# A change to a kernel

A Trainium2 kernel in raw Bass. Each change is traced through the code before it is run; then its result is given, and at the end why.

## The inputs

From the reference program:

~~~python
kernel_name = 'mk_xattn_ffn_d1_seqx_r4_1ec210'
~~~

The reference program's inputs, by name, type and shape:

~~~text
x: float32 [4, 512, 512]
ctx_512: float32 [4, 1601, 128]
L0_xattn_Wq: float32 [2048, 512]
L0_xattn_w_kc_q: float32 [16, 128, 384]
L0_xattn_w_kc_kv: float32 [16, 128, 128]
L0_xattn_W_qr: float32 [16, 384, 64]
L0_xattn_W_kr: float32 [16, 128, 64]
L0_xattn_Wo: float32 [512, 2048]
L0_ffn_router_w: float32 [512, 8]
L0_ffn_router_b: float32 [8]
L0_ffn_expert_w: float32 [8, 512, 512]
L0_ffn_expert_b: float32 [8, 512]
L0_ffn_proj_w: float32 [512, 512]
L0_ffn_proj_b: float32 [512]
L0_ffn_norm_w: float32 [512]
~~~

## The kernel

This version passes the check below. Parts that the changes do not touch are left out, as marked.

~~~python
from contextlib import ExitStack
import numpy as np
import concourse.bass as bass
from concourse import mybir
F32 = mybir.dt.float32
F32R = mybir.dt.float32r
U32 = mybir.dt.uint32
I32 = mybir.dt.int32
ACT = mybir.ActivationFunctionType
ALU = mybir.AluOpType
AX = mybir.AxisListType
P = 128
B, S, D = 4, 512, 512
L, C = 1601, 128
H, K, CQ, R = 16, 128, 384, 64
E = 8
LT = (L + P - 1) // P
LR = L - (LT - 1) * P
ST = S // P
KD = D // P
QT = CQ // P
CH = 402
CHUNKS = [(c * CH, min(CH, L + 1 - c * CH), min(CH, L - c * CH)) for c in range(4)]
GROUPS = [range(4 * g, min(4 * g + 4, LT)) for g in range(4)]
HW = S // 2
NT = B * ST
LN_EPS, RMS_EPS = 1e-5, 1e-6
WK = D + 2 * CQ
LK = L + 1
OUT_STAGE = (2, 2, 3, 3)
EARLY = {"ew": [P, E * KD, D], "pb": [P, D], "rw_in": [P, KD, E], "rb": [P, E], "iota": [P, P], "ids": [P, NT],
         "x8": [P, 8, D]}
# ... lines 33 to 38 stand in the diff
    def has(self, d):
        return self.h is None or 0 <= self.h + d < H
def heads_of(eng, b, step, first=True, last=True):
    n0 = b * H
    for h in range(H + 1):
# ... lines 44 to 49 left out
def build(nc, x, kv, w_first, w_keys, w_fold, router_w, router_b, expert_w, expert_b, proj_w,
          proj_b, norm_w, rope_q, rope_k, iota, out):
    with ExitStack() as ctx:
        sem = lambda name: ctx.enter_context(nc.semaphore(name))
        x1_dram = nc.dram_tensor("x1_scratch", (P, NT, D), F32).ap()
        fold_o = nc.dram_tensor("wo_scratch", (H, P, D), F32).ap()
        x1_stored = sem("x1_stored")
        with ExitStack() as mem:
            early = {name: mem.enter_context(nc.sbuf_tensor("early_" + name, shape, F32))
                     for name, shape in EARLY.items()}
        everyone = lambda v: v.rearrange("(a n) -> a n", a=1).broadcast_to([P, v.shape[0]])
        expert_inputs = [(early["x8"][:], x1_dram[:, 0:8, :]), (early["rw_in"][:], router_w),
                         (early["iota"][:], iota[:, 0:P]), (early["ids"][:], iota[:, P:P + NT]),
                         (early["rb"][:], everyone(router_b)), (early["pb"][:], everyone(proj_b))]
# ... lines 64 to 76 stand in the diff
    sb = lambda name, shape, dt=F32: mem.enter_context(nc.sbuf_tensor(name, shape, dt))
    pair = lambda name, shape: (sb(name + "_hi", shape, F32R), sb(name + "_lo", shape, F32R))
    over = lambda stack, name, shape: stack.enter_context(nc.sbuf_tensor(name, shape, F32))
    with ExitStack() as shared:
        kv_in = over(shared, "kv_in", [P, LT, C])
        trig_k = over(shared, "trig_k", [P, 2, LT, C // 2])
    xnT = pair("xnT", [P, KD, S])
    wq_hi = sb("wq_hi", [P, D], F32R)
    with ExitStack() as shared:
        wq_in = over(shared, "wq_in", [P, D])
# ... lines 87 to 95 left out
    with ExitStack() as shared:
        x_next = over(shared, "x_next", [P, ST, D])
        stats = over(shared, "stats", [P, ST, 6])
        mv = over(shared, "mv", [P, ST, 2])
        var, std, rstd = (over(shared, name, [P, ST]) for name in ("var", "std", "rstd"))
    with ExitStack() as shared:
        straight = over(shared, "straight", [P, QT, S])
# ... lines 103 to 106 left out
    with ExitStack() as shared:
        xn = [over(shared, f"xn{p}", [P, D]) for p in (0, 1)]
# ... lines 109 to 111 left out
    kr = [[sb(f"kr{two}_{p}", [P, LK], F32R) for p in (0, 1)] for two in (0, 1)]
# ... lines 113 to 124 left out
    with ExitStack() as shared:
        kv_r, kv_t = over(shared, "kv_r", [P, LT, C]), over(shared, "kv_t", [P, LT, C])
    eT = [pair(f"eT{f}", [P, LT, HW]) for f in (0, 1)]
    psum = lambda name, shape: mem.enter_context(nc.psum_tensor(name, shape, F32))
# ... lines 129 to 132 left out
    tables_in, kv_loaded, x_in = sem("tables_in"), sem("kv_loaded"), sem("x_in")
    rotary_in = sem("rotary_in")
    x1_loaded, wk_loaded, fold_loaded = sem("x1_loaded"), sem("wk_loaded"), sem("fold_loaded")
    made_o, copied_o, o_stored = sem("made_o"), sem("copied_o"), sem("o_stored")
    wk_hi, wk_lo = sem("wk_hi"), sem("wk_lo")
    kr_ready, kr_hi, kr_lo = sem("kr_ready"), sem("kr_hi"), sem("kr_lo")
    first_kr_hi, first_kr_lo = sem("first_kr_hi"), sem("first_kr_lo")
    a_placed, b_placed = sem("a_placed"), sem("b_placed")
    wq_loaded, wr_loaded, wo_loaded = sem("wq_loaded"), sem("wr_loaded"), sem("wo_loaded")
    ident_zero, ident_ready, pad_ready = sem("ident_zero"), sem("ident_ready"), sem("pad_ready")
    stat_made, var_ready, eps_added, std_ready, rstd_ready, xn_ready = (sem("stat_made"), sem("var_ready"),
        sem("eps_added"), sem("std_ready"), sem("rstd_ready"), sem("xn_ready"))
    kv_mult, kv_roped, kv_hi, kv_lo = sem("kv_mult"), sem("kv_roped"), sem("kv_hi"), sem("kv_lo")
    pro_turned, pro_hi, pro_lo = sem("pro_turned"), sem("pro_hi"), sem("pro_lo")
    wq_hi, wq_lo, wo_hi, wo_lo = sem("wq_hi"), sem("wq_lo"), sem("wo_hi"), sem("wo_lo")
    wr_hi, wr_lo = sem("wr_hi"), sem("wr_lo")
    scores_ready, max_part, nmax_ready = sem("scores_ready"), sem("max_part"), sem("nmax_ready")
    exp_done, sum_done, recip_done = sem("exp_done"), sem("sum_done"), sem("recip_done")
    e_turned, e_hi, e_lo = sem("e_turned"), sem("e_hi"), sem("e_lo")
    pv_done, ctx_hi, ctx_lo = sem("pv_done"), sem("ctx_hi"), sem("ctx_lo")
    qa_ready, qa_hi, qa_lo = sem("qa_ready"), sem("qa_hi"), sem("qa_lo")
    qb_ready, rope_mult, rope_sum = sem("qb_ready"), sem("rope_mult"), sem("rope_sum")
    rope_hi, rope_lo = sem("rope_hi"), sem("rope_lo")
    qc_ready, qc_hi, qc_lo = sem("qc_ready"), sem("qc_hi"), sem("qc_lo")
    op_ready, op_done = sem("op_ready"), sem("op_done")
    f32 = lambda ap: ap.bitcast(F32)
    with nc.Block() as block:
        @block.sync
        def _(sp):
# ... lines 162 to 171 left out
            def load_residual(b, first):
                if not first:
                    sp.wait_ge(x1_stored, b * 16)
# ... lines 175 to 197 left out
            def place_keys(n, two, p, i):
                lo, width, _ = CHUNKS[2 * p + i]
# ... lines 200 to 253 left out
        def _(pool):
# ... lines 255 to 269 left out
            def rope(n, m):
                pool.wait_ge(rope_mult, n * 3 + max(2, m + 1))
                nc.gpsimd.tensor_tensor(straight[:, m, :], straight[:, m, :], turned_q[:, m, :], ALU.add).then_inc(rope_sum, 1)
# ... lines 273 to 305 left out
        def _(pe):
# ... lines 307 to 310 left out
            def keys(n, p, c, bank):
                if c == 0:
                    pe.wait_ge(wk_lo, n + 1)
                lo, width, _ = CHUNKS[c]
                split_product(bank[:, 0:width], [w[:] for w in wk[p]], [k[:, lo:lo + width] for k in kvT],
                              True, True).then_inc(kr_ready, 1)
            def keys_between(at, i):
# ... lines 318 to 322 left out
                lo, width, _ = CHUNKS[2 * at.p + i]
# ... lines 324 to 349 left out
            def scores(at, t, c):
                lo, width, _ = CHUNKS[c]
# ... lines 352 to 364 left out
            def turn(n, h, t, g, added=None):
                if g < 3:
                    last_key = min((GROUPS[g][-1] + 1) * P, L)
                    pe.wait_ge(exp_done, n * 16 + (4 * t + -(-last_key // CH)))
                if not (h == 0 and t == 0 and g < 2):
                    pe.wait_ge(e_lo, n * 16 + (4 * t + g - 1))
                if added is not None:
                    pe.wait_ge(op_done, added)
                for i, lt in enumerate(GROUPS[g]):
                    rows = min(P, L - lt * P)
                    mm = nc.tensor.transpose(turn_bank[g % 2][0:rows, i, :], e32[:, lt * P:lt * P + rows], ident[:])
                mm.then_inc(e_turned, 1)
# ... lines 377 to 381 left out
            def context(n, half, part, first=False):
                out = ctx_bank[:, half * HW:(half + 1) * HW]
                if part == 0:
                    pe.wait_ge(e_lo, n * 16 + (8 * half + 8))
                    if not first:
                        pe.wait_ge(ctx_lo, n * 2 + half)
                kp, ep = ((0, 0), (0, 1), (1, 0))[part]
                for lt in range(LT):
                    rows = min(P, L - lt * P)
                    mm = nc.tensor.matmul(out, kvl[kp][0:rows, lt, :], eT[half][ep][0:rows, lt, :],
# ... lines 392 to 412 left out
            def head(at):
                n = at.n
                here, before, after, later = at.has(0), at.has(-1), at.has(1), at.has(2)
                def score(t, c):
                    if here:
                        scores(at, t, c)
                def turned(t, g):
                    if here:
                        turn(n, at.h, t, g, outputs_before(n, t + 1, g, before))
                def turned_before(g):
                    if before:
                        turn(n - 1, None, ST - 1, g, outputs_before(n, 0, g, at.has(-2)))
# ... lines 425 to 445 left out
                if at.fold and here and before:
# ... lines 447 to 475 left out
                if here:
# ... lines 477 to 484 left out
                if here:
# ... lines 486 to 538 left out
        def _(act):
            def hi(out, in_):
                return nc.scalar.activation(out, in_, ACT.Copy)
# ... lines 542 to 544 left out
            def turn_hi(n, h, t, g):
                act.wait_ge(e_turned, n * 16 + (4 * t + g + 1))
                half, k = t // 2, len(GROUPS[g])
                rows = P if g < 3 else LR
                if g == 0 and t % 2 == 0 and h != 0:
                    act.wait_ge(pv_done, n * 2 + (half - 1))
                hi(eT[half][0][0:rows, 4 * g:4 * g + k, (t % 2) * P:(t % 2 + 1) * P], turn_bank[g % 2][0:rows, 0:k, :]).then_inc(e_hi, 1)
# ... lines 552 to 559 left out
            def first_keys_hi(n, two, c, bank):
                act.wait_ge(kr_ready, n * 2 + (c + 1))
                lo, width, _ = CHUNKS[c]
# ... lines 563 to 578 left out
            def context_hi(n, half):
                act.wait_ge(pv_done, n * 2 + (half + 1))
                cols = slice(half * HW, (half + 1) * HW)
                hi(ctxT[0][:, cols], ctx_bank[:, cols]).then_inc(ctx_hi, 1)
            def head(at):
                n = at.n
                here, before, after, later = at.has(0), at.has(-1), at.has(1), at.has(2)
                def turned(t, g):
                    if here:
# ... lines 588 to 591 left out
                def exps(t):
                    if here:
# ... lines 594 to 596 left out
                        for c, (lo, _, width) in enumerate(CHUNKS):
# ... lines 598 to 666 left out
            def batch(b, first, last):
# ... lines 668 to 672 left out
                if not first:
                    act.wait_ge(op_done, n0 * 4)
                    act.dma_start(x1_dram[:, bass.ds(b * ST - ST, ST), :], x1[:]).then_inc(x1_stored, 16)
# ... lines 676 to 702 left out
            act.dma_start(x1_dram[:, B * ST - ST:B * ST, :], x1[:]).then_inc(x1_stored, 16)
        @block.vector
        def _(dve):
# ... lines 706 to 717 left out
            def turn_lo(n, t, g):
                dve.wait_ge(e_hi, n * 16 + (4 * t + g + 1))
                half, k = t // 2, len(GROUPS[g])
                rows = P if g < 3 else LR
                cols = slice((t % 2) * P, (t % 2 + 1) * P)
                low(eT[half][1][0:rows, 4 * g:4 * g + k, cols], turn_bank[g % 2][0:rows, 0:k, :],
                    eT[half][0][0:rows, 4 * g:4 * g + k, cols]).then_inc(e_lo, 1)
            def reciprocal(n, p):
                dve.wait_ge(exp_done, n * 16 + 16)
                nc.vector.tensor_reduce(rsum[:], sums[:, p], AX.X, ALU.add).then_inc(sum_done, 1)
                dve.wait_ge(sum_done, n + 1)
                nc.vector.reciprocal(recip[:, p], rsum[:]).then_inc(recip_done, 1)
            def first_keys_lo(n, b, two, c, bank):
                lo, width, _ = CHUNKS[c]
# ... lines 732 to 749 left out
            def context_lo(n, half):
                dve.wait_ge(ctx_hi, n * 2 + (half + 1))
                cols = slice(half * HW, (half + 1) * HW)
                low(ctxT[1][:, cols], ctx_bank[:, cols], ctxT[0][:, cols]).then_inc(ctx_lo, 1)
            def add_output(n, p, j, first):
# ... lines 755 to 760 left out
                nc.vector.scalar_tensor_tensor(x1[:, j, :], out, recip[:, p, j:j + 1], x1[:, j, :],
                                               ALU.mult, ALU.add).then_inc(op_done, 1)
            def norm_stats(b):
# ... lines 764 to 771 left out
                nc.vector.tensor_scalar(var[:], mv[:, :, 1], LN_EPS, None, ALU.add).then_inc(eps_added, 1)
# ... lines 773 to 793 left out
            def rope_keys_sums(b):
                dve.wait_ge(kv_mult, b * 3 + 3)
                nc.vector.tensor_tensor(kv_r[:, :, 0:hc], kv_r[:, :, 0:hc], kv_t[:, :, 0:hc], ALU.subtract).then_inc(kv_roped, 1)
                nc.vector.tensor_tensor(kv_r[:, :, hc:C], kv_r[:, :, hc:C], kv_t[:, :, hc:C], ALU.add).then_inc(kv_roped, 1)
            def head(at):
                n = at.n
                here, before, after, later = at.has(0), at.has(-1), at.has(1), at.has(2)
                def maximum(t, c):
                    if here:
                        dve.wait_ge(scores_ready, n * 16 + (4 * t + c + 1))
                        nc.vector.tensor_reduce(mx[:, c:c + 1], score_bank[:, c, 0:CHUNKS[c][2]], AX.X, ALU.max).then_inc(max_part, 1)
                def shift(t):
                    if here:
                        dve.wait_ge(max_part, n * 16 + (4 * t + 4))
                        nc.vector.tensor_reduce(nmax[:, at.p, t:t + 1], mx[:], AX.X, ALU.max, negate=True).then_inc(nmax_ready, 1)
                def turned(t, g):
                    if here:
# ... lines 811 to 902 left out
            def first_rope(n, m):
                dve.wait_ge(rope_mult, n * 3 + max(2, m + 1))
                nc.vector.tensor_tensor(straight[:, m, :], straight[:, m, :], turned_q[:, m, :], ALU.add).then_inc(rope_sum, 1)
# ... lines 906 to 937 left out
            dve.wait_ge(ident_ready, 1)
            pad_keys()
            norm_stats(0)
            norm(0, 0)
# ... lines 942 to 948 stand in the diff
    z_dram = nc.dram_tensor("z_scratch", (NT * P, D), F32).ap()
    h_dram = nc.dram_tensor("h_scratch", (TILES * P, D), F32).ap()
    ew_lo = sb("ew_lo", [P, E * KD, D], F32R)
    for name, shape in list(EARLY.items())[1:-1]:
# ... lines 953 to 965 stand in the diff
        pw_in = over(whole, "pw_in", [P, KD, D])
    pw_lo = sb("pw_lo", [P, KD, D], F32R)
    pw = (sb("pw_hi", [P, KD, D], F32R), pw_lo)
    whole_weights = lambda e: pw_in[:] if e == E else early["ew"][:, e * KD:(e + 1) * KD, :]
    split_weights = lambda e: tuple(w[:] for w in pw) if e == E else tuple(w[:, e * KD:(e + 1) * KD, :] for w in ew)
# ... lines 971 to 990 stand in the diff
        ("top1", "top2", "best", "gap", "ratio", "den", "w1", "w2"))
    rev, share, tiles_of, first_tile = (sb("r_" + name, [P, E]) for name in ("rev", "share", "tiles_of", "first_tile"))
    pos, lane_of, tile_of = (sb("r_" + name, [P, 2 * NT]) for name in ("pos", "lane_of", "tile_of"))
    tile_sum = sb("r_tile_sum", [P, TAU])
    expert_of = sb("r_expert_of", [P, TAU], I32)
    place_of = sb("r_place_of", [P, 2 * NT], U32)
    token_of = sb("r_token_of", [P, TAU], U32)
    spare = sb("r_spare", [P, 1])
    ss, ms, rms, rrms = (sb("y_" + name, [P, NT]) for name in ("ss", "ms", "rms", "rrms"))
    psum = lambda name, shape: mem.enter_context(nc.psum_tensor(name, shape, F32))
    hid_bank = [psum(f"hid_bank{i}", [P, D]) for i in range(4)]
    z_bank = [psum(f"z_bank{i}", [P, KD, P]) for i in (0, 1)]
    logit_bank, count_bank = psum("logit_bank", [P, NT, 2 * E]), psum("count_bank", [P, 512])
# ... lines 1004 to 1068 stand in the diff
            for i in range(3):
                sp.wait_ge(s[f"out_stored{i}"], 16 * len(range(i, NT, 3)))
        @block.gpsimd
        def _(pool):
            nc.gpsimd.memset(ident[:], 0.0).then_inc(s["tables_set"], 1)
            pool.wait_ge(s["tables_set"], 1)
            nc.gpsimd.affine_select(out=ident[:], in_=ident[:], compare_op=ALU.not_equal, fill=1.0, base=0,
                                    pattern=[[-1, P]], channel_multiplier=1).then_inc(s["tables_ready"], 1)
            nc.gpsimd.memset(ones[:], 1.0).then_inc(s["tables_set"], 1)
            pool.wait_ge(s["tables_set"], 2)
            nc.gpsimd.affine_select(out=earlier[:], in_=ones[:], compare_op=ALU.is_gt, fill=0.0, base=0,
# ... lines 1080 to 1131 stand in the diff
                nc.tensor.matmul(out_ap, w[0], xx[0], start=first, stop=False)
                nc.tensor.matmul(out_ap, w[0], xx[1], start=False, stop=False)
                return nc.tensor.matmul(out_ap, w[1], xx[0], start=False, stop=last)
            def turn(bank, src, done):
                for k in range(KD):
                    mm = nc.tensor.transpose(bank[:, k, :], src[:, k * P:(k + 1) * P], ident[:])
                mm.then_inc(done, 1)
# ... lines 1139 to 1142 left out
            def turn_z(n):
                pe.wait_ge(s["z_ready"], n + 1)
                if n >= 2:
                    pe.wait_ge(s["z_lo"], n - 1)
                turn(z_bank[n % 2], tile_at(n), s["z_turned"])
            def route(n):
                pe.wait_ge(s["z_lo"], n + 1)
                hi, lo = zT[n % 2]
                for k in range(KD):
                    nc.tensor.matmul(logit_bank[:, n, :], hi[:, k, :], rw[:, k].rearrange("p a e -> p (a e)"),
                                     start=k == 0, stop=False)
                    mm = nc.tensor.matmul(logit_bank[:, n, 0:E], lo[:, k, :], rw[:, k, 0, :],
                                          start=False, stop=k == KD - 1)
                mm.then_inc(s["routed"], 1)
# ... lines 1157 to 1164 left out
            pe.wait_ge(s["chosen"], 1)
            nc.tensor.matmul(before_bank, earlier[:], whole(either), start=True, stop=True)
            nc.tensor.matmul(total_bank, ones[:], whole(either), start=True, stop=True).then_inc(s["counted"], 1)
            for c in range(2 * NT // 4):
                pe.wait_ge(s["here_ready"], c + 1)
                for i in range(4):
                    j = 4 * c + i
                    mm = nc.tensor.matmul(token_bank, here[c % 2][:, i, :], token[:, j // NT, j % NT, :],
                                          start=j == 0, stop=j == 2 * NT - 1)
                mm.then_inc(s["here_used"], 1)
            def turn_rows(t):
# ... lines 1176 to 1178 left out
                turn(z_bank[t % 2], zin[t % 4], s["t_turned"])
            def hidden(t):
                e = pe.value_load(expert_of[0:1, t:t + 1], min_val=0, max_val=E - 1)
# ... lines 1182 to 1184 left out
                own = [w[:].rearrange("p (e k) d -> p e k d", e=E)[:, bass.ds(e, 1)].rearrange("p a k d -> p (a k) d") for w in ew]
                over_width(hid_bank[t % 4][:], zT[t % 2], lambda k: [w[:, k, :] for w in own], s["hid_ready"])
            pe.wait_ge(s["tiles_ready"], 1)
            pe.wait_ge(s["w_lo_dve"], len(OWN))
            pe.wait_ge(s["w_lo_pool"], E - len(OWN))
            turn_rows(0)
            for t in range(TILES):
                if t + 1 < TILES:
                    turn_rows(t + 1)
                hidden(t)
            def turn_comb(n):
# ... lines 1196 to 1202 stand in the diff
                    pe.wait_ge(s["y_ready"], n - 1)
                over_width(hid_bank[n % 2][:], zT[n % 2], lambda k: [t[:, k, :] for t in pw], s["projected"])
            pe.wait_ge(s["pw_lo"], 1)
            pe.wait_ge(s["hid_added"], TILES)
# ... lines 1207 to 1212 left out
        def _(act):
            def hi(out_ap, in_):
                return nc.scalar.activation(out_ap, in_, ACT.Copy)
            def z_root(g):
                act.wait_ge(s["z_var"], g + 1)
                four = slice(4 * g, 4 * g + 4)
                nc.scalar.activation(std[:, four], var[:, four], ACT.Sqrt).then_inc(s["z_std"], 1)
            def z_norm(n):
                act.wait_ge(s["z_bias"], n // 4 + 1)
                nc.scalar.activation(tile_at(n), tile_at(n), ACT.Identity, bias=shift[:, n:n + 1],
                                     scale=rstd[:, n:n + 1]).then_inc(s["z_ready"], 1)
            def z_high(n):
                act.wait_ge(s["z_turned"], n + 1)
                if n >= 2:
                    act.wait_ge(s["routed"], n - 1)
                hi(zT[n % 2][0][:], z_bank[n % 2][:]).then_inc(s["z_hi"], 1)
            def weights_high(e):
                act.wait_ge(weights_in[e], 16)
                hi(split_weights(e)[0], whole_weights(e)).then_inc(s["w_hi"], 1)
            act.wait_ge(experts_in, EARLY_DMAS)
# ... lines 1233 to 1237 left out
            for g in range(4):
                for i in range(4):
# ... lines 1240 to 1242 left out
                    if i == 1:
                        weights_high(SPLIT[2 * g])
                if g < 2:
                    z_root(g + 2)
                weights_high(SPLIT[2 * g + 1])
            act.wait_ge(s["gap_ready"], 1)
            nc.scalar.activation(ratio[:], gap[:], ACT.Exp).then_inc(s["ratio_ready"], 1)
            def rows_high(t):
# ... lines 1251 to 1253 left out
                hi(zT[t % 2][0][:], z_bank[t % 2][:]).then_inc(s["t_hi"], 1)
# ... lines 1255 to 1258 left out
            for t in range(TILES + 1):
                if t + 1 < TILES:
                    rows_high(t + 1)
                if t >= 1:
                    silu(t - 1)
                if t == 2:
# ... lines 1265 to 1272 stand in the diff
                    act.wait_ge(s["projected"], n - 1)
                hi(zT[n % 2][0][:], z_bank[n % 2][:]).then_inc(s["c_hi"], 1)
            def square(n):
                act.wait_ge(s["y_ready"], n + 1)
                nc.scalar.activation(hid_bank[2 + n % 2][:], y[n % 2][:], ACT.Square, accum_out=ss[:, n:n + 1]).then_inc(s["squared"], 1)
            def y_root(n):
                act.wait_ge(s["ms_ready"], n + 1)
                nc.scalar.activation(rms[:, n:n + 1], ms[:, n:n + 1], ACT.Sqrt).then_inc(s["rms_ready"], 1)
            act.wait_ge(s["weights_ready"], 1)
# ... lines 1282 to 1294 left out
        def _(dve):
# ... lines 1296 to 1298 left out
            def step(ins):
                steps[0] += 1
                ins.then_inc(s["dve_step"], 1)
                dve.wait_ge(s["dve_step"], steps[0])
            def z_stats(g):
# ... lines 1304 to 1310 stand in the diff
                nc.vector.memset(spare[:], 0.0)
                for n in range(4 * g, 4 * g + 3):
                    nc.vector.bn_aggr(mv[:, n, :], stats[:, n % 4, :])
                step(nc.vector.bn_aggr(mv[:, 4 * g + 3, :], stats[:, 3, :]))
                four = slice(4 * g, 4 * g + 4)
                nc.vector.tensor_scalar(var[:, four], mv[:, four, 1], LN_EPS, None, ALU.add).then_inc(s["z_var"], 1)
            def z_scale(g):
                four = slice(4 * g, 4 * g + 4)
                dve.wait_ge(s["z_std"], g + 1)
                step(nc.vector.reciprocal(rstd[:, four], std[:, four]))
                nc.vector.scalar_tensor_tensor(shift[:, four], mv[:, four, 0], -1.0, rstd[:, four], ALU.mult, ALU.mult).then_inc(s["z_bias"], 1)
            def z_low(n):
                dve.wait_ge(s["z_hi"], n + 1)
                low(zT[n % 2][1][:], z_bank[n % 2][:], zT[n % 2][0][:]).then_inc(s["z_lo"], 1)
            def weights_low(e):
                dve.wait_ge(s["w_hi"], SPLIT.index(e) + 1)
                low(split_weights(e)[1], whole_weights(e), split_weights(e)[0]).then_inc(s["w_lo_dve"], 1)
            dve.wait_ge(s["rw_hi"], 1)
            low(rw[:, :, 1, :], rw_in[:], rw[:, :, 0, :]).then_inc(s["rw_lo"], 1)
            nc.vector.tensor_scalar(rev[:], iota[:, 0:E], -1.0, float(E), ALU.mult, ALU.add)
# ... lines 1331 to 1334 left out
            for g in range(4):
# ... lines 1336 to 1340 left out
                if g < 3:
                    weights_low(OWN[g])
            def choose(k, left, top):
                step(nc.vector.tensor_reduce(top[:], left[:], AX.X, ALU.max))
                step(nc.vector.tensor_tensor(level[:], left[:], by_row(top[:], E), ALU.is_equal))
# ... lines 1346 to 1351 stand in the diff
            choose(0, logits, top1)
            step(nc.vector.scalar_tensor_tensor(rest[:], hot[:, 0].rearrange("p e n -> p n e"), -3e38, logits[:], ALU.mult, ALU.add))
            choose(1, rest, top2)
            nc.vector.tensor_tensor(whole(either), hot[:, 0].rearrange("p e n -> p (e n)"), hot[:, 1].rearrange("p e n -> p (e n)"), ALU.add).then_inc(s["chosen"], 1)
            nc.vector.tensor_tensor(gap[:], top2[:], top1[:], ALU.subtract).then_inc(s["gap_ready"], 1)
            step(nc.vector.tensor_scalar(chain[:], by_expert(iota[:, 0:NT], E), 0.0, None, ALU.is_gt))
            dve.wait_ge(s["counted"], 1)
            step(nc.vector.tensor_tensor_scan(whole(reach), whole(chain), total_bank, 0.0, ALU.mult, ALU.add))
            step(nc.vector.tensor_scalar(share[:], reach[:, :, NT - 1], 1.0 / P, None, ALU.mult))
            step(nc.vector.tensor_tensor(over_tile[:], by_row(share[:], NT), by_expert(iota[:, 0:NT], E), ALU.is_gt))
# ... lines 1362 to 1370 stand in the diff
            for k in (0, 1):
                step(nc.vector.tensor_tensor(placed[:, k], hot[:, k], offset[:], ALU.mult))
            step(nc.vector.tensor_reduce(pos[:].rearrange("p (k n) -> p k n", k=2), placed[:].rearrange("p k e n -> p k n e"), AX.X, ALU.add))
            step(nc.vector.tensor_scalar(tile_of[:], pos[:], 1.0 / P, -(P - 1.0) / (2 * P), ALU.mult, ALU.add))
            step(nc.vector.tensor_scalar(tile_of[:], tile_of[:], ROUND, None, ALU.add))
            step(nc.vector.tensor_scalar(tile_of[:], tile_of[:], ROUND, None, ALU.subtract))
            step(nc.vector.scalar_tensor_tensor(lane_of[:], tile_of[:], -float(P), pos[:], ALU.mult, ALU.add))
            def lanes(c):
                if c >= 2:
# ... lines 1380 to 1400 stand in the diff
            def bias(t):
                e = dve.value_load(expert_of[0:1, t:t + 1], min_val=0, max_val=E - 1)
                dve.wait_ge(s["hid_ready"], t + 1)
                if t >= 3:
                    dve.wait_ge(s[f"h_stored{t % 3}"], 16 * (t // 3))
                nc.vector.tensor_tensor(h[t % 3][:], hid_bank[t % 4][:], eb[:, bass.ds(e, 1), :].rearrange("p a d -> p (a d)"),
                                        ALU.add).then_inc(s["hid_added"], 1)
            dve.wait_ge(s["tiles_ready"], 1)
            rows_low(0)
            for t in range(TILES + 1):
                if t + 1 < TILES:
                    rows_low(t + 1)
                if t == 1:
                    dve.wait_ge(s["eb_in"], 16 * E)
                if t >= 1:
                    bias(t - 1)
                if t == 4:
                    dve.wait_ge(s["pw_hi"], 1)
# ... lines 1419 to 1434 stand in the diff
                nc.vector.tensor_scalar(ms[:, n:n + 1], ss[:, n:n + 1], 1.0 / D, RMS_EPS, ALU.mult, ALU.add).then_inc(s["ms_ready"], 1)
            def finish(n):
# ... lines 1437 to 1442 stand in the diff
            comb_low(0)
            for n in range(NT + 1):
                if n >= 1:
                    add_residual(n - 1)
# ... lines 1447 to 1458 left out
def _layout(inputs):
# ... lines 1460 to 1478 left out
    ew = a["L0_ffn_expert_w"].reshape(E, KD, P, D).transpose(0, 2, 1, 3)
    pw = a["L0_ffn_proj_w"].reshape(KD, P, D).transpose(1, 0, 2)
    rw = a["L0_ffn_router_w"].reshape(KD, P, E).transpose(1, 0, 2)
    iota = np.concatenate([np.broadcast_to(np.arange(P), (P, P)), np.arange(NT * P).reshape(NT, P).T], axis=1).astype(np.float32)
    return {"x": a["x"], "kv": a["ctx_512"], "w_first": w_first, "w_keys": w_keys, "w_fold": w_fold,
            "router_w": rw, "router_b": a["L0_ffn_router_b"], "expert_w": ew, "expert_b": a["L0_ffn_expert_b"],
            "proj_w": pw, "proj_b": a["L0_ffn_proj_b"], "norm_w": a["L0_ffn_norm_w"],
            "rope_q": rope_q.astype(np.float32), "rope_k": rope_k.astype(np.float32), "iota": iota}
# ... lines 1487 to 1496 left out
~~~

## The check

Each version is built for the chip and then run in the instruction-level simulator with its race detector on. The run must end, and the outputs must be finite and agree with the reference within bounds. A version can fail by a data race, a semaphore race, a deadlock, NaN or inf, wrong values, a read of memory that it has not written, or a refusal by the build. The simulator fills memory that was never written with NaN and refuses most reads of bytes that still belong to an earlier tile.

## Change 1, to the kernel above

~~~diff
--- before.py
+++ after.py
@@ -33,6 +33,7 @@
 TILES = (2 * NT * P + E * (P - 1)) // P
 TAU = TILES + 1
 ROUND = 1.5 * 2.0 ** 23
+SPLIT = (3, 0, 4, 1, 5, 2, 6, 7)
 class Place:
     def __init__(self, h, n, b, made, p, two, fold, next_batch=None):
         self.h, self.n, self.b, self.made, self.p, self.two, self.fold, self.next_batch = h, n, b, made, p, two, fold, next_batch
@@ -64,13 +65,13 @@
         experts_in = sem("experts_in")
         weights_in = [sem(f"expert_weights_in{e}") for e in range(E)]
         expert_inputs = [(place, src, experts_in) for place, src in expert_inputs]
-        for e in (3, 0, 4, 1, 5, 2, 6, 7):
+        for e in SPLIT[:4]:
             expert_inputs.append((early["ew"][:, e * KD:(e + 1) * KD, :], expert_w[e], weights_in[e]))
         with ExitStack() as mem:
             attention(nc, mem, sem, x, kv, w_first, w_keys, w_fold, fold_o, rope_q, rope_k, x1_dram, x1_stored,
                       expert_inputs)
         with ExitStack() as mem:
-            experts(nc, mem, sem, x1_dram, x1_stored, early, experts_in, weights_in, proj_w, expert_b,
+            experts(nc, mem, sem, x1_dram, x1_stored, early, experts_in, weights_in, expert_w, proj_w, expert_b,
                     everyone(norm_w), out)
 def attention(nc, mem, sem, x, kv, w_first, w_keys, w_fold, fold_o, rope_q, rope_k, x1_dram, x1_stored,
               expert_inputs):
@@ -942,7 +943,7 @@
             norm(0, 1)
             rope_keys_products(0, True)
             batches(dve, batch)
-def experts(nc, mem, sem, x1_dram, x1_stored, early, experts_in, weights_in, proj_w, expert_b, norm_w, out):
+def experts(nc, mem, sem, x1_dram, x1_stored, early, experts_in, weights_in, expert_w, proj_w, expert_b, norm_w, out):
     sb = lambda name, shape, dt=F32: mem.enter_context(nc.sbuf_tensor(name, shape, dt))
     pair = lambda name, shape: (sb(name + "_hi", shape, F32R), sb(name + "_lo", shape, F32R))
     over = lambda stack, name, shape, dt=F32: stack.enter_context(nc.sbuf_tensor(name, shape, dt))
@@ -953,13 +954,19 @@
         sb("kept_" + name, shape)
     with ExitStack() as shared:
         over(shared, "kept_x8", EARLY["x8"])
-    zin = [sb(f"zin{i}", [P, D]) for i in range(4)]
     with ExitStack() as shared:
         token = over(shared, "token", [P, 2, NT, TAU], F32R)
+        here = [over(shared, f"here{i}", [P, 4, P], F32R) for i in (0, 1)]
+        logits, level, rest = (over(shared, name, [P, NT, E]) for name in ("logits", "level", "rest"))
+        hot = over(shared, "hot", [P, 2, E, NT])
+        either, reach, offset = (over(shared, name, [P, E, NT]) for name in ("either", "reach", "offset"))
+        placed = over(shared, "placed", [P, 2, E, NT])
+        below = over(shared, "below", [P, TAU, E])
+    zin = [sb(f"zin{i}", [P, D]) for i in range(4)]
     h = [sb(f"h{i}", [P, D]) for i in range(3)]
     x_res = [sb("x_res0", [P, D])]
     with ExitStack() as shared:
-        rows = [[over(shared, f"rows{k}_{i}", [P, D]) for k in (0, 1)] for i in range(3)]
+        rows = [[over(shared, f"rows{k}_{i}", [P, D]) for k in (0, 1)] for i in range(5)]
         y = [over(shared, f"y{i}", [P, D]) for i in (0, 1)]
     ew = (sb("ew_hi", [P, E * KD, D], F32R), ew_lo)
     with ExitStack() as whole:
@@ -971,20 +978,14 @@
     rw = sb("rw", [P, KD, 2, E], F32R)
     zT = [pair(f"zT{p}", [P, KD, P]) for p in (0, 1)]
     with ExitStack() as shared:
-        here = [over(shared, f"here{i}", [P, 4, P], F32R) for i in (0, 1)]
-        logits, level, rest = (over(shared, name, [P, NT, E]) for name in ("logits", "level", "rest"))
-        hot = over(shared, "hot", [P, 2, E, NT])
-        either, reach, offset = (over(shared, name, [P, E, NT]) for name in ("either", "reach", "offset"))
-        placed = over(shared, "placed", [P, 2, E, NT])
-        below = over(shared, "below", [P, TAU, E])
-        over_tile = over(shared, "over_tile", [P, E, NT])
+        x8_late = over(shared, "x8_late", [P, 8, D])
     eb = sb("eb", [P, E, D])
     pb, rb, rw_in, iota, ids, x8 = (early[name] for name in ("pb", "rb", "rw_in", "iota", "ids", "x8"))
     nw = sb("nw", [P, D])
     z_plus = [sb(f"z_plus{i}", [P, D]) for i in range(3)]
     x_res += [sb(f"x_res{i}", [P, D]) for i in (1, 2)]
     ident, earlier, ones = sb("ident2", [P, P]), sb("earlier", [P, P]), sb("ones", [P, P])
-    chain = sb("chain", [P, E, NT])
+    chain, over_tile = sb("chain", [P, E, NT]), sb("over_tile", [P, E, NT])
     stats, mv = sb("z_stats", [P, 4, 6]), sb("z_mv", [P, NT, 2])
     var, std, rstd, shift = (sb("z_" + name, [P, NT]) for name in ("var", "std", "rstd", "shift"))
     top1, top2, best, gap, ratio, den, w1, w2 = (sb("r_" + name, [P, NT]) for name in
@@ -1004,65 +1005,74 @@
     before_bank, total_bank = count_bank[:, 0:P], count_bank[:, P:2 * P]
     token_bank = count_bank[:, 2 * P:2 * P + TAU]
     names = """pw_in nw_in w_hi w_lo_dve w_lo_pool pw_hi pw_lo rw_hi rw_lo tables_set tables_ready
-        half_in2 half_in3 z_var z_std z_bias z_ready z_stored z_turned z_hi z_lo plus_ready
-        plus_stored0 plus_stored1 routed dve_step gap_ready ratio_ready weights_ready chosen counted
+        late_in2 late_in3 z_var z_std z_bias z_ready z_stored z_turned z_hi z_lo plus_ready
+        z_back0 z_back1 plus_stored0 plus_stored1 routed dve_step gap_ready ratio_ready weights_ready chosen counted
         tiles_ready places_ready here_ready here_used tokens_ready eb_in
         zin_in0 zin_in1 zin_in2 zin_in3 t_turned t_hi t_lo hid_ready hid_added h_ready
-        h_stored0 h_stored1 h_stored2 rows_in0 rows_in1 rows_in2 scaled comb_ready c_turned c_hi c_lo projected
-        plus_in0 plus_in1 plus_in2 res_in0 res_in1 res_in2 y_ready squared ms_ready rms_ready
-        fin_ready out_ready out_stored0 out_stored1 out_stored2""".split()
+        h_stored0 h_stored1 h_stored2 rows_in0 rows_in1 rows_in2 rows_in3 rows_in4 scaled comb_ready c_turned c_hi c_lo projected
+        res_in0 res_in1 res_in2 y_ready squared ms_ready rms_ready
+        fin_ready pool_out dve_out out_stored0 out_stored1 out_stored2""".split()
     s = {name: sem("x_" + name) for name in names}
     EARLY_DMAS = 16 * 6
     f32 = lambda ap: ap.bitcast(F32)
-    SPLIT = (3, 0, 4, 1, 5, 2, 6, 7)
     OWN = (0, 1, 2)
-    half = lambda g: x8[:, g % 2 * 4:g % 2 * 4 + 4, :]
-    tile_at = lambda n: x8[:, n % 8, :]
+    four_of = lambda g: (x8 if g < 2 else x8_late)[:, g % 2 * 4:g % 2 * 4 + 4, :]
+    tile_at = lambda n: four_of(n // 4)[:, n % 4, :]
     whole = lambda t: t[:].rearrange("p e n -> p (e n)")
     by_expert = lambda v, k: v.rearrange("p (o e) -> p o e", o=1).broadcast_to([P, k, v.shape[1]])
     by_row = lambda v, k: v.rearrange("p (n o) -> p n o", o=1).broadcast_to([P, v.shape[1], k])
+    added = lambda n: ("dve_out", n // 3 + 1) if n % 3 == 2 else ("pool_out", n - n // 3 + 1)
     out_rows = out.rearrange("b s d -> (b s) d").rearrange("(n p) d -> p n d", p=P)
     z_rows = z_dram.rearrange("(n p) d -> p n d", p=P)
     with nc.Block() as block:
         @block.sync
         def _(sp):
             sp.wait_ge(x1_stored, 16 * B)
+            for g in (2, 3):
+                sp.dma_start(four_of(g), x1_dram[:, 4 * g:4 * g + 4, :]).then_inc(s[f"late_in{g}"], 16)
+            for e in SPLIT[4:]:
+                sp.dma_start(whole_weights(e), expert_w[e]).then_inc(weights_in[e], 16)
             sp.dma_start(pw_in[:], proj_w).then_inc(s["pw_in"], 16)
             sp.dma_start(nw[:], norm_w).then_inc(s["nw_in"], 16)
-            def store_plus(n):
-                sp.wait_ge(s["plus_ready"], n + 1)
-                sp.dma_start(plus_dram[:, n, :], z_plus[n % 2][:]).then_inc(s[f"plus_stored{n % 2}"], 16)
             plus_dram = nc.dram_tensor("plus_scratch", (P, NT, D), F32).ap()
             for g in range(4):
                 sp.wait_ge(s["z_ready"], 4 * g + 4)
-                sp.dma_start(z_rows[:, 4 * g:4 * g + 4, :], half(g)).then_inc(s["z_stored"], 16)
-                for n in range(4 * g, 4 * g + 4):
-                    store_plus(n)
-                if g < 2:
-                    sp.wait_ge(s["z_stored"], 16 * g + 16)
-                    sp.wait_ge(s["z_turned"], 4 * g + 4)
-                    sp.dma_start(half(g), x1_dram[:, 4 * g + 8:4 * g + 12, :]).then_inc(s[f"half_in{g + 2}"], 16)
-            sp.wait_ge(s["here_used"], 2 * NT // 4)
-            sp.wait_ge(s["places_ready"], 1)
+                sp.dma_start(z_rows[:, 4 * g:4 * g + 4, :], four_of(g)).then_inc(s["z_stored"], 16)
+            sp.wait_ge(s["z_stored"], 16 * 4)
+            sp.wait_ge(s["z_turned"], NT)
             for e in range(E):
                 sp.dma_start(eb[:, e, :], expert_b[e].rearrange("(a n) -> a n", a=1).broadcast_to([P, D])).then_inc(s["eb_in"], 16)
             def load_residual(n):
                 if n >= 3:
                     sp.wait_ge(s["y_ready"], n - 2)
-                sp.dma_start(z_plus[n % 3][:], plus_dram[:, n, :]).then_inc(s[f"plus_in{n % 3}"], 16)
+                sp.dma_start(z_plus[n % 3][:], plus_dram[:, n, :]).then_inc(s[f"res_in{n % 3}"], 16)
                 if n >= 3:
                     sp.wait_ge(s[f"out_stored{n % 3}"], 16 * (n // 3))
                 sp.dma_start(x_res[n % 3][:], x1_dram[:, n, :]).then_inc(s[f"res_in{n % 3}"], 16)
+            def fetch_normed(n):
+                if n >= 2:
+                    sp.wait_ge(s[f"plus_stored{n % 2}"], 16 * (n // 2))
+                sp.dma_start(z_plus[n % 2][:], z_rows[:, n, :]).then_inc(s[f"z_back{n % 2}"], 16)
+            def store_plus(n):
+                sp.wait_ge(s["plus_ready"], n + 1)
+                sp.dma_start(plus_dram[:, n, :], z_plus[n % 2][:]).then_inc(s[f"plus_stored{n % 2}"], 16)
             for t in range(TILES):
                 sp.wait_ge(s["h_ready"], t + 1)
                 sp.dma_start(h_dram[t * P:(t + 1) * P, :], h[t % 3][:]).then_inc(s[f"h_stored{t % 3}"], 16)
-                if t == 4:
-                    for p in (0, 1):
-                        sp.wait_ge(s[f"plus_stored{p}"], 16 * (NT // 2))
+                if t % 2 == 0 and t // 2 < NT:
+                    if t >= 2:
+                        store_plus(t // 2 - 1)
+                    fetch_normed(t // 2)
+                if t == 2 * NT:
+                    store_plus(NT - 1)
+                if t == TILES - 4:
+                    for i in (0, 1):
+                        sp.wait_ge(s[f"plus_stored{i}"], 16 * (NT // 2))
                     for n in range(3):
                         load_residual(n)
             for n in range(NT):
-                sp.wait_ge(s["out_ready"], n + 1)
+                name, count = added(n)
+                sp.wait_ge(s[name], count)
                 sp.dma_start(out_rows[:, n, :], x_res[n % 3][:]).then_inc(s[f"out_stored{n % 3}"], 16)
                 if n + 3 < NT:
                     load_residual(n + 3)
@@ -1080,52 +1090,48 @@
                                     pattern=[[1, P]], channel_multiplier=-1).then_inc(s["tables_ready"], 1)
             pool.wait_ge(experts_in, EARLY_DMAS)
             def plus(n):
-                pool.wait_ge(s["z_ready"], n + 1)
-                if n >= 2:
-                    pool.wait_ge(s[f"plus_stored{n % 2}"], 16 * (n // 2))
-                nc.gpsimd.tensor_tensor(z_plus[n % 2][:], tile_at(n), pb[:], ALU.add).then_inc(s["plus_ready"], 1)
+                pool.wait_ge(s[f"z_back{n % 2}"], 16 * (n // 2 + 1))
+                nc.gpsimd.tensor_tensor(z_plus[n % 2][:], z_plus[n % 2][:], pb[:], ALU.add).then_inc(s["plus_ready"], 1)
             def weights_low(e):
                 pool.wait_ge(s["w_hi"], SPLIT.index(e) + 1)
                 hi, lo = split_weights(e)
                 nc.gpsimd.tensor_tensor(lo, whole_weights(e), f32(hi), ALU.subtract).then_inc(s["w_lo_pool"], 1)
-            shared = [e for e in SPLIT if e not in OWN]
-            for g in range(4):
-                weights_low(shared[g])
-                for n in range(4 * g, 4 * g + 4):
-                    plus(n)
-            for e in shared[4:]:
-                weights_low(e)
+            for e in SPLIT:
+                if e not in OWN:
+                    weights_low(e)
             def gather(t):
                 if t >= 4:
                     pool.wait_ge(s["t_turned"], t - 3)
                 nc.gpsimd.indirect_dma_start(zin[t % 4][:], None, z_dram, bass.IndirectOffsetOnAxis(ap=token_of[:, t:t + 1], axis=0)
                                              ).then_inc(s[f"zin_in{t % 4}"], 16)
             pool.wait_ge(s["z_stored"], 16 * 4)
-            pool.wait_ge(s["plus_ready"], NT)
             pool.wait_ge(s["z_turned"], NT)
             pool.wait_ge(s["tokens_ready"], 1)
             for t in range(TILES):
                 gather(t)
+                if t % 2 == 0 and 6 <= t < 6 + 2 * NT:
+                    plus(t // 2 - 3)
             def fetch(n):
-                if n >= 3:
-                    pool.wait_ge(s["c_turned"], n - 2)
+                if n >= 5:
+                    pool.wait_ge(s["c_turned"], n - 4)
                 for k in (0, 1):
-                    nc.gpsimd.indirect_dma_start(rows[n % 3][k][:], None, h_dram,
+                    nc.gpsimd.indirect_dma_start(rows[n % 5][k][:], None, h_dram,
                                                  bass.IndirectOffsetOnAxis(ap=place_of[:, k * NT + n:k * NT + n + 1], axis=0)
-                                                 ).then_inc(s[f"rows_in{n % 3}"], 16)
+                                                 ).then_inc(s[f"rows_in{n % 5}"], 16)
             def residual(n):
                 pool.wait_ge(s["fin_ready"], n + 1)
-                pool.wait_ge(s[f"res_in{n % 3}"], 16 * (n // 3 + 1))
-                nc.gpsimd.tensor_tensor(x_res[n % 3][:], y[n % 2][:], x_res[n % 3][:], ALU.add).then_inc(s["out_ready"], 1)
+                pool.wait_ge(s[f"res_in{n % 3}"], 32 * (n // 3 + 1))
+                nc.gpsimd.tensor_tensor(x_res[n % 3][:], y[n % 2][:], x_res[n % 3][:], ALU.add).then_inc(s["pool_out"], 1)
             pool.wait_ge(s["hid_ready"], TILES)
             for i in range(3):
                 pool.wait_ge(s[f"h_stored{i}"], 16 * len(range(i, TILES, 3)))
-            for n in range(3):
+            for n in range(5):
                 fetch(n)
             for n in range(NT):
-                if n + 3 < NT:
-                    fetch(n + 3)
-                residual(n)
+                if n + 5 < NT:
+                    fetch(n + 5)
+                if n % 3 != 2:
+                    residual(n)
         @block.tensor
         def _(pe):
             def split_product(out_ap, w, xx, first, last):
@@ -1196,7 +1202,7 @@
                 pe.wait_ge(s["comb_ready"], n + 1)
                 if n >= 2:
                     pe.wait_ge(s["c_lo"], n - 1)
-                turn(z_bank[n % 2], rows[n % 3][0], s["c_turned"])
+                turn(z_bank[n % 2], rows[n % 5][0], s["c_turned"])
             def project(n):
                 pe.wait_ge(s["c_lo"], n + 1)
                 if n >= 2:
@@ -1265,8 +1271,8 @@
                     act.wait_ge(s["pw_in"], 16)
                     hi(pw[0][:], pw_in[:]).then_inc(s["pw_hi"], 1)
             def scale_rows(n):
-                act.wait_ge(s[f"rows_in{n % 3}"], 32 * (n // 3 + 1))
-                nc.scalar.activation(rows[n % 3][0][:], rows[n % 3][0][:], ACT.Copy, scale=w1[:, n:n + 1]).then_inc(s["scaled"], 1)
+                act.wait_ge(s[f"rows_in{n % 5}"], 32 * (n // 5 + 1))
+                nc.scalar.activation(rows[n % 5][0][:], rows[n % 5][0][:], ACT.Copy, scale=w1[:, n:n + 1]).then_inc(s["scaled"], 1)
             def comb_high(n):
                 act.wait_ge(s["c_turned"], n + 1)
                 if n >= 2:
@@ -1304,7 +1310,7 @@
                 if g < 2:
                     dve.wait_ge(experts_in, EARLY_DMAS)
                 else:
-                    dve.wait_ge(s[f"half_in{g}"], 16)
+                    dve.wait_ge(s[f"late_in{g}"], 16)
                 for i in range(3):
                     nc.vector.bn_stats(stats[:, i, :], tile_at(4 * g + i))
                 step(nc.vector.bn_stats(stats[:, 3, :], tile_at(4 * g + 3)))
@@ -1346,6 +1352,7 @@
                 step(nc.vector.tensor_tensor(level[:], level[:], by_expert(rev[:], NT), ALU.mult))
                 step(nc.vector.tensor_reduce(best[:], level[:], AX.X, ALU.max))
                 step(nc.vector.tensor_tensor(hot[:, k].rearrange("p e n -> p n e"), level[:], by_row(best[:], E), ALU.is_equal))
+            dve.wait_ge(s["z_stored"], 16 * 2)
             dve.wait_ge(s["routed"], NT)
             step(nc.vector.tensor_tensor(logits[:], logit_bank[:, :, E:2 * E], by_expert(rb[:], NT), ALU.add))
             step(nc.vector.tensor_tensor(logits[:], logit_bank[:, :, 0:E], logits[:], ALU.add))
@@ -1362,9 +1369,6 @@
             step(nc.vector.tensor_reduce(tiles_of[:], over_tile[:], AX.X, ALU.add))
             step(nc.vector.tensor_tensor_scan(first_tile[:], ones[:, 0:E], tiles_of[:], 0.0, ALU.mult, ALU.add))
             step(nc.vector.tensor_tensor(first_tile[:], first_tile[:], tiles_of[:], ALU.subtract))
-            step(nc.vector.tensor_tensor(below[:], by_expert(first_tile[:], TAU), by_row(iota[:, 0:TAU], E), ALU.is_le))
-            step(nc.vector.tensor_reduce(tile_sum[:], below[:], AX.X, ALU.add))
-            nc.vector.tensor_scalar(expert_of[:], tile_sum[:], -1.0, None, ALU.add).then_inc(s["tiles_ready"], 1)
             step(nc.vector.tensor_tensor(whole(offset), whole(reach), total_bank, ALU.subtract))
             step(nc.vector.tensor_tensor(whole(offset), whole(offset), before_bank, ALU.add))
             step(nc.vector.scalar_tensor_tensor(offset[:], by_row(first_tile[:], NT), float(P), offset[:], ALU.mult, ALU.add))
@@ -1380,21 +1384,22 @@
                     dve.wait_ge(s["here_used"], c - 1)
                 nc.vector.tensor_tensor(here[c % 2][:], by_expert(iota[:], 4), by_row(lane_of[:, 4 * c:4 * c + 4], P),
                                         ALU.is_equal).then_inc(s["here_ready"], 1)
-            dve.wait_ge(s["z_stored"], 16 * 4)
-            dve.wait_ge(s["plus_ready"], NT)
             for k in (0, 1):
                 step(nc.vector.tensor_tensor(token[:, k], by_expert(iota[:, 0:TAU], NT), by_row(tile_of[:, k * NT:(k + 1) * NT], TAU), ALU.is_equal))
             for k in (0, 1):
                 step(nc.vector.tensor_tensor(token[:, k], f32(token[:, k]), by_row(ids[:], TAU), ALU.mult))
             for c in range(2 * NT // 4):
                 lanes(c)
+            dve.wait_ge(s["here_used"], 2 * NT // 4)
+            nc.vector.tensor_copy(token_of[:], token_bank).then_inc(s["tokens_ready"], 1)
+            step(nc.vector.tensor_tensor(below[:], by_expert(first_tile[:], TAU), by_row(iota[:, 0:TAU], E), ALU.is_le))
+            step(nc.vector.tensor_reduce(tile_sum[:], below[:], AX.X, ALU.add))
+            nc.vector.tensor_scalar(expert_of[:], tile_sum[:], -1.0, None, ALU.add).then_inc(s["tiles_ready"], 1)
             nc.vector.tensor_copy(place_of[:], pos[:]).then_inc(s["places_ready"], 1)
             dve.wait_ge(s["ratio_ready"], 1)
             step(nc.vector.tensor_scalar(den[:], ratio[:], 1.0, None, ALU.add))
             step(nc.vector.reciprocal(w1[:], den[:]))
             nc.vector.tensor_tensor(w2[:], ratio[:], w1[:], ALU.mult).then_inc(s["weights_ready"], 1)
-            dve.wait_ge(s["here_used"], 2 * NT // 4)
-            nc.vector.tensor_copy(token_of[:], token_bank).then_inc(s["tokens_ready"], 1)
             def rows_low(t):
                 dve.wait_ge(s["t_hi"], t + 1)
                 low(zT[t % 2][1][:], z_bank[t % 2][:], zT[t % 2][0][:]).then_inc(s["t_lo"], 1)
@@ -1419,16 +1424,17 @@
                     low(pw[1][:], pw_in[:], pw[0][:]).then_inc(s["pw_lo"], 1)
             def combine(n):
                 dve.wait_ge(s["scaled"], n + 1)
-                nc.vector.scalar_tensor_tensor(rows[n % 3][0][:], rows[n % 3][1][:], w2[:, n:n + 1], rows[n % 3][0][:],
+                nc.vector.scalar_tensor_tensor(rows[n % 5][0][:], rows[n % 5][1][:], w2[:, n:n + 1], rows[n % 5][0][:],
                                                ALU.mult, ALU.add).then_inc(s["comb_ready"], 1)
             def comb_low(n):
                 dve.wait_ge(s["c_hi"], n + 1)
                 low(zT[n % 2][1][:], z_bank[n % 2][:], zT[n % 2][0][:]).then_inc(s["c_lo"], 1)
             def add_residual(n):
                 dve.wait_ge(s["projected"], n + 1)
-                dve.wait_ge(s[f"plus_in{n % 3}"], 16 * (n // 3 + 1))
+                dve.wait_ge(s[f"res_in{n % 3}"], 32 * (n // 3 + 1))
                 if n >= 2:
-                    dve.wait_ge(s["out_ready"], n - 1)
+                    name, count = added(n - 2)
+                    dve.wait_ge(s[name], count)
                 nc.vector.tensor_tensor(y[n % 2][:], hid_bank[n % 2][:], z_plus[n % 3][:], ALU.add).then_inc(s["y_ready"], 1)
             def mean_square(n):
                 dve.wait_ge(s["squared"], n + 1)
@@ -1437,6 +1443,10 @@
                 dve.wait_ge(s["rms_ready"], n + 1)
                 step(nc.vector.reciprocal(rrms[:, n:n + 1], rms[:, n:n + 1]))
                 nc.vector.scalar_tensor_tensor(y[n % 2][:], y[n % 2][:], rrms[:, n:n + 1], nw[:], ALU.mult, ALU.mult).then_inc(s["fin_ready"], 1)
+                if n % 3 == 2:
+                    dve.wait_ge(s["fin_ready"], n + 1)
+                    dve.wait_ge(s[f"res_in{n % 3}"], 32 * (n // 3 + 1))
+                    nc.vector.tensor_tensor(x_res[n % 3][:], y[n % 2][:], x_res[n % 3][:], ALU.add).then_inc(s["dve_out"], 1)
             dve.wait_ge(s["nw_in"], 16)
             combine(0)
             combine(1)
~~~

### Trace

1. The hunks in order.
- `SPLIT` moves to module level. Attention now loads `SPLIT[:4]`, and `experts` takes `expert_w`.
- `token`, `here`, `logits`, `level`, `rest`, `hot`, `either`, `reach`, `offset`, `placed` and `below` move to the place of `kept_x8`, in front of `zin`, `h` and `x_res0`. `rows` grows from 3 to 5 pairs.
- `x8_late` shares space with `eb`; `over_tile` gets its own space.
- Names: `late_in2/3`, `z_back0/1`, `rows_in3/4`, `pool_out`, `dve_out` are new; `plus_in*` folds into `res_in*`; `half_in*` and `out_ready` go.
- SP: late loads go first, four z stores run without waits between them, `eb` loads follow, and the plus work moves into the tile loop.
- Pool: `plus` works in place on `z_plus`; `fetch` runs five deep; `residual` runs for n%3 != 2.
- PE and ACT: `rows` indices change to n % 5.
- DVE: `wait_ge(s["z_stored"], 16 * 2)` is added, the waits for 64 and for `plus_ready` are removed, `below`/`expert_of` and `token_of` move, and `finish` adds one residual in three.

2. Space at x8. `x8` is 8*512*4 = 16384 bytes per partition. The moved set: token 2*16*40*4 = 5120, here 2*2048 = 4096, logits/level/rest 1536, hot 1024, either/reach/offset 1536, placed 1024, below 40*8*4 = 1280, in total 15616. It fits inside the 16384 bytes. `zin` (8192), `h` (6144) and `x_res0` (2048) also total 16384 and lie over the same bytes.

3. Late loads. `x8_late` is filled once by `late_in2` and `late_in3`, each with its own semaphore and one DMA, so 16 is a full count. DVE waits on `late_in{g}` before `bn_stats`. The later four weights go to `early["ew"]`, and ACT waits on `weights_in[e]` at 16. `eb` then overwrites `x8_late` only after SP's `z_stored` 64 and `z_turned` 16, which cover the store reads and the transposes. That reuse is ordered.

4. Who guards the DVE writes over `x8`? `logits` starts at byte 5120+4096 = 9216, inside tile 4 of `x8` (8192 to 10239). Tiles 4 to 7 are read by the store for g = 1: `sp.dma_start(z_rows[:, 4 * g:4 * g + 4, :], four_of(g)).then_inc(s["z_stored"], 16)`. PE's reads are covered by `routed` at NT. The DMA read rests on `dve.wait_ge(s["z_stored"], 16 * 2)`.

5. Can that wait be met without stores 0 and 1 being complete? In the old code SP waited `z_stored` 16 after store 0 and 32 after store 1, so store 2 could not start while either was open. Those waits are removed. The loop now is `wait_ge(z_ready, 4)`, store 0; `wait_ge(z_ready, 8)`, store 1; `wait_ge(z_ready, 12)`, store 2; `wait_ge(z_ready, 16)`, store 3. All four increment the single `z_stored`.
`z_ready` comes from ACT's `z_norm`, which waits on `z_bias`; nothing printed in that chain needs `z_stored`. By the time DVE reaches the new wait, it has passed its `for g in range(4)` loop, so stores 2 and 3 may be issued and in flight.

6. Arithmetic of the count. Each store covers 128 partitions, so 16 engines each post one. With store 0 complete (16), store 1 on 10 engines (10) and store 2 on 6 of those engines (6), the total is 32 while store 1 still reads on six engines. The Trainium skill, on DMA bandwidth and descriptors, states that two DMAs in flight on one semaphore can fill the count early, and asks for one semaphore per in-flight slot. The same page states that completion is not FIFO per issuing engine. So sharing one SP queue does not close the question: the wait for 32 can be met by increments of stores 2 and 3. This is a semaphore race, and its consequence is a write of `logits` beside the read of store 1.

7. Do other shared semaphores have the same fault? `res_in{i}` takes two DMAs per trip, and its waits are for 32*(n//3+1). `load_residual(n + 3)` is issued only after SP's wait on `added(n)`, and for n = 0 that producer already waited for 32. `add_residual(0)` waited too. Only full totals are waited on. `rows_in{i}` likewise uses 32*(n//5+1), with the next fetch behind `c_turned`. `z_back{i}` has one DMA at a time: `fetch_normed(2)` waits `plus_stored0` at 16, which follows `plus(0)`. SP and Pool wait `z_stored` only at 64, the final total.

8. Does the plus work lock up? TILES = 5112//128 = 39. At SP's t = 2, `store_plus(0)` needs `plus(0)`, which Pool does after `gather(6)`; that needs `t_turned` 3, and h tile 2 already required `turn_rows(2)`. In the middle, t = 16 needs `plus(7)` after `gather(20)`, with `t_turned` 17, also already met. Last, t = 32 needs `plus(15)` after `gather(36)`, with `t_turned` 33, met as well. In return `plus(n)` needs `fetch_normed(n)` at SP's t = 2n, which does not need a later gather. No cycle results.

9. Moved table reads. `gather` overwrites token bytes only after `tokens_ready`, which follows `here_used` 8. `below` is consumed by DVE before `bias`, and `x_res0` is loaded only at t = 35. `place_of` has lost its SP wait, but DVE writes it before `rows_low` and `bias`, whose increments lead through `h_ready` and `h_stored` to `fetch`. Counts for `added`: n = 0, 1, 3 give pool_out 1, 2, 3; n = 2 gives dve_out 1. They match the increments.

10. Weighing. Slot arithmetic, the plus pipeline and the split residual hold up. The fault met first is DVE's partial wait on `z_stored`: nothing orders stores 2 and 3 after it or after stores 0 and 1. The race on tile 4's bytes is its consequence at the following writes, so the data race ranks second. The forecast is that the race detector refuses this version over `z_stored` as a semaphore race.

Verdict before the run: it fails with a semaphore race (chance of passing: 8 in 100).

### Result

The version failed with a semaphore race.

~~~text
SemaphoreRace: DVE (I-33710) waits for semaphore $196 x_z_stored >= 32, which can be met by SP (I-29568) (incremented it to 16), SP (I-29570) (incremented it to 32) and also by SP (I-29572) (incremented it to 48), SP (I-29574) (incremented it to 64): on hardware the wait may pass after either.
~~~

## Trying a fix

Steps 5 and 6 found this fault. In the message, stores 0 and 1 bring `x_z_stored` to 16 and 32, which DVE's new wait counts; stores 2 and 3 bring 48 and 64. The repair orders those two behind the first pair's completion.

~~~diff
--- before.py
+++ after.py
@@ -1038,4 +1038,6 @@
             for g in range(4):
                 sp.wait_ge(s["z_ready"], 4 * g + 4)
+                if g == 2:
+                    sp.wait_ge(s["z_stored"], 16 * 2)
                 sp.dma_start(z_rows[:, 4 * g:4 * g + 4, :], four_of(g)).then_inc(s["z_stored"], 16)
             sp.wait_ge(s["z_stored"], 16 * 4)
~~~

Only stores 0 and 1 can be open when SP waits for 32, their full total; stores 2 and 3 are issued after it. DVE's wait for 32 therefore proves the reads of `x8` finished, and the waits for 64 keep their totals. SP's wait needs only two issued stores, so it adds no cycle. The remaining risk is a fault hidden behind this one, in the overlays, the plus pipeline or left-out lines; the printed counts and byte ranges show none. Chance of passing: 85 in 100.

The patched version passed the check.

The run confirms in the simulator that SP's wait clears the refusal and that no second fault shows; the patched version was not run on a chip. The patch cures the fault: stores 2 and 3 are now issued after both counted stores are complete. It adds more order than DVE's wait needs, giving up the overlap of those two pairs, a small part of the change. The waits for 64 needed no mending.

## Why change 1 failed

An increment that a wait did not count is safe only when it is ordered after the wait, or after the increments that it counted; otherwise reaching the count does not prove that the counted DMAs are complete. The message names the two counted increments and the two that can stand in for them, and the Trainium skill's DMA page gives the mechanism. Before the change, SP's waits kept stores 0 and 1 apart from the later ones, and DVE waited only for the final 64.

A chip could be harmed too: `logits` starts at byte 9216, inside tile 4, which store 1 may still be reading, so wrong rows could reach `z_dram` (not run).

The trace in hindsight. The forecast was right, and by the real cause; steps 5 and 6 decided it, and step 6's 16 + 10 + 6 = 32 is a sound example. Step 1 is false in "four z stores run without waits between them": each still waits for `z_ready`, as step 5 lists; the waits on `z_stored`, `z_turned` and `plus_ready` between them went. Step 7 holds if its "full totals" are read as totals of whole rounds: for `rows_in{i}` and `res_in{i}` the next round's DMAs are issued behind the waits. The pass of the patched version bears out steps 7 to 9 in the simulator. Step 5's "nothing printed in that chain needs `z_stored`" leaves left-out ACT and DVE lines unseen; the message confirms that nothing there orders stores 2 and 3 after DVE's wait or after the increments of stores 0 and 1.

To carry over. When a change removes the waits that kept DMAs on one semaphore apart, check each wait below the final total: increments of later DMAs in flight can meet it, so, unless the wait is raised to that total, the later group needs its own semaphore, or its increments must be ordered after the early group is complete or after the wait itself.
